# A change to a kernel

A Trainium2 kernel in raw Bass. Each change is traced through the code before it is run; then its result is given, and at the end why.

## The inputs

From the reference program:

~~~python
kernel_name = 'mk_adj_resnorm_d2_adj_256_1b742d'
_drawn_inputs = setup_inputs
def setup_inputs(seed: int = 0):
    np.random.seed(seed)
    _w = jnp.asarray
    def _rec_inputs():
        import jax
        import jax.numpy as jnp
        _gk = jax.random.key(seed)
        x = -0.0005207 + 1.001 * jax.random.normal(jax.random.fold_in(_gk, 1), (8192, 256), jnp.float32)
        _a = jax.random.bernoulli(jax.random.fold_in(_gk, 2), 0.00390625, (8192, 8192))
        _af = _a.astype(jnp.float32)
        _af = _af * jax.random.uniform(jax.random.fold_in(_gk, 3), (8192, 8192), jnp.float32, 0.05, 0.999999)
        adj = _af
        return x, adj
    x, adj = _rec_inputs()
    def _L0_gnn_setup():
        import jax, jax.numpy as jnp
        import numpy as np
        N = 8192
        D = 256
        DENSITY = 0.02
        key = jax.random.key(seed)
        k1, k2, k3, k4 = jax.random.split(key, 4)
        inputs = jax.random.normal(k1, (N, D), dtype=jnp.float32)
        vals = jax.random.uniform(k2, (N, N), dtype=jnp.float32, minval=0.1, maxval=1.0)
        mask = jax.random.uniform(k3, (N, N), dtype=jnp.float32) < DENSITY
        adj = jnp.where(mask, vals, 0.0)
        H_v = 0.1 * jax.random.normal(k4, (D, 1), dtype=jnp.float32)
        return {'inputs': inputs, 'adj': adj, 'H_v': H_v}
    _L0_gnn_all = _L0_gnn_setup()
    _L0_gnn_in = {k: v for k, v in _L0_gnn_all.items() if k in ('H_v', )}
    del _L0_gnn_all
    def _L1_gnn_setup():
        import jax, jax.numpy as jnp
        import numpy as np
        N = 8192
        D_IN = 256
        D_OUT = 256
        key = jax.random.key(seed)
        k1, k2, k3 = jax.random.split(key, 3)
        x = jax.random.normal(k1, (N, D_IN), dtype=jnp.float32)
        adj = jax.random.uniform(k2, (N, N), dtype=jnp.float32)
        W = jax.random.normal(k3, (D_OUT, D_IN), dtype=jnp.float32) * (1.0 / np.sqrt(D_IN))
        return {'x': x, 'adj': adj, 'W': W}
    _L1_gnn_all = _L1_gnn_setup()
    _L1_gnn_in = {k: v for k, v in _L1_gnn_all.items() if k in ('W', )}
    del _L1_gnn_all
    return {
        "x": x,
        "adj": adj,
        "L0_gnn_H_v": _L0_gnn_in["H_v"],
        "L1_gnn_W": _L1_gnn_in["W"],
    }
def setup_inputs(seed=0):
    import zlib
    import numpy as np
    out = dict(_drawn_inputs(seed))
    spreads = {}
    factors = {}
    for name, (base, spread) in spreads.items():
        noise = np.random.default_rng([zlib.crc32(name.encode()), seed]).standard_normal(out[name].shape)
        drawn = base * np.exp(spread * noise) if base else spread * noise
        out[name] = jnp.asarray(drawn.astype(out[name].dtype))
    for name, factor in factors.items():
        out[name] = (out[name] * factor).astype(out[name].dtype)
    return out
~~~

## The kernel

This version passes the check below. Parts that the changes do not touch are left out, as marked.

~~~python
from contextlib import ExitStack
import math
import concourse.bass as bass
from concourse import mybir
ALU = mybir.AluOpType
ACT = mybir.ActivationFunctionType
F32 = mybir.dt.float32
F16 = mybir.dt.float16
BF16 = mybir.dt.bfloat16
I32 = mybir.dt.int32
AX_X = mybir.AxisListType.X
P = 128
N = 8192
D = 256
NB = N // P
GROUP = 1024
TILES = GROUP // P
STEPS = N // GROUP
LOAD = 2048
LOADS = N // LOAD
SLOTS = 3
RING = 4
QUARTERS = 4
QUARTER = NB // QUARTERS
# ... lines 25 to 30 stand in the diff
    return SLOTS * r + off
def ahead(off, t, k, steps):
    more, k = divmod(k + steps, STEPS)
    return off + more, does(t, more), k
def does(t, lag):
    return t is None or 0 <= t + lag < NB
def graph_network(nc, x, adj, h_v, w, out):
    scores_row = nc.dram_tensor("scores_row", (NB, P), F32).ap()
    y_rows = nc.dram_tensor("y_rows", (N, ROW), F32).ap()
    x1_rows = nc.dram_tensor("x1_rows", (N, ROW), F32).ap()
    with ExitStack() as ctx:
        ident = ctx.enter_context(nc.sbuf_tensor("ident", [P, P], F32))
        least_sum = ctx.enter_context(nc.sbuf_tensor("least_sum", [P, 1], F32))
        attention_layer(nc, x, adj, h_v, scores_row, y_rows, ident, least_sum)
        convolution_layer(nc, adj, w, y_rows, x1_rows, out, ident, least_sum)
def attention_layer(nc, x, adj, h_v, scores_row, y_rows, ident, least_sum):
# ... lines 47 to 50 left out
    with ExitStack() as ctx:
        def sb(name, shape, dt):
            return ctx.enter_context(nc.sbuf_tensor(name, shape, dt))
        def sem(name):
            return ctx.enter_context(nc.semaphore(name))
        x_parts = sb("x_parts", [P, NB, 2, D], F16)
        scores = sb("scores", [P, N], F32)
# ... lines 58 to 82 left out
        ones = early[0:1, 3 * D:3 * D + P]
        squares = sb("squares", [P, QUARTERS], F32)
        top = sb("top", [P, 1], F32)
        small = sb("small", [1, 8], F32)
        gains = sb("gains", [P, 2], F32)
        turned = [ctx.enter_context(nc.psum_tensor(f"turned{i}", [P, GROUP], F32)) for i in range(2)]
        acc = [ctx.enter_context(nc.psum_tensor(f"acc{i}", [P, 2 * D], F32)) for i in range(SLOTS)]
        scores_turned, top_turned, spread = acc[1], acc[2][:, 0:P], acc[2][:, P:P + 2]
# ... lines 91 to 98 left out
        scores_in = [sem(f"scores_in{i}") for i in range(LOADS)]
        squared = sem("squared")
        topped = sem("topped")
        top_turn = sem("top_turn")
        bound_ready = sem("bound_ready")
        rooted = sem("rooted_bound")
        chain = sem("prepare_chain")
        gain_pair = sem("gain_pair")
        gain_spread = sem("gain_spread")
        gains_ready = sem("gains_ready")
        x_high = sem("x_high")
        x_low = sem("x_low")
        loaded = [sem(f"loaded{i}") for i in range(SLOTS * LOADS)]
# ... lines 112 to 136 left out
        PAIRS = STEPS // 2
        HIGH_BY_ACT = [k for k in range(1, STEPS, 2) if k not in HIGH_BY_DVE]
        LOW_BY_POOL = [k for k in range(1, STEPS, 2) if k not in LOW_BY_DVE]
        def periods(eng, period):
            for t in (-3, -2, -1, 0):
                period(0, t, t)
            with eng.Fori(0, 20) as r:
                for off in (1, 2, 3):
                    period(r, off, None)
            for t in (61, 62, 63, 64):
                period(0, t, t)
        def static_below(r, g, n):
            return isinstance(r, int) and g < n
        def await_dma_turned(eng, r, off, k):
            eng.wait_ge(dma_turned[k % RING], 32 * (2 * value(r, off) + k // RING + 1))
        def low_place(off, k):
            return logits[:, off % SLOTS, k * GROUP:k * GROUP + GROUP // 2].bitcast(F16)
        def await_part(eng, by_dve, dve_steps, by_other, other_steps, r, off, k):
# ... lines 155 to 171 left out
            def load(r, off, c):
                sp.dma_start(logits[:, off % SLOTS, c * LOAD:(c + 1) * LOAD],
                             adj[bass.ds(value(r, off) * P, P), c * LOAD:(c + 1) * LOAD]
                             ).then_inc(loaded[(off % SLOTS) * LOADS + c], 16)
# ... lines 176 to 241 left out
            def period(r, off, t):
                for k in range(STEPS):
                    o, there, _ = ahead(off, t, k, SCALE_AHEAD)
                    if there:
                        part = logits[:, o % SLOTS, k * GROUP:(k + 1) * GROUP]
                        if t == -2 and k % 2 == 0:
                            pool.wait_ge(scores_in[k // 2], 16)
                        pool.wait_ge(marked, STEPS * value(r, o) + k + 1)
                        pool.wait_ge(adj_summed, STEPS * value(r, o) + k + 1)
                        pool.tensor_tensor(part, part, scores[:, k * GROUP:(k + 1) * GROUP],
                                           ALU.mult).then_inc(scaled, 1)
                    o, there, kk = ahead(off, t, k, PARTS_AHEAD)
                    if there and kk in LOW_BY_POOL:
                        subtract_high(pool, r, o, kk).then_inc(low_by_pool, 1)
# ... lines 256 to 294 left out
            def period(r, off, t):
                for k in range(STEPS):
                    o, there, kk = ahead(off, t, k, MARK_AHEAD)
                    if there:
                        sum_adj(r, o, kk)
                    if t == -2 and k % 2 == 1:
                        x_high_part(k // 2)
                    o, there, kk = ahead(off, t, k, PE_AHEAD)
                    if there and kk % 2 == 0:
                        high_from_psum(r, o, kk)
                    o, there, kk = ahead(off, t, k, PARTS_AHEAD)
                    if there and kk in HIGH_BY_ACT:
                        to, of = make_high(act, r, o, kk)
                        act.activation(to, of, ACT.Copy).then_inc(high_by_act, 1)
                    o, there, kk = ahead(off, t, k, EXP_AHEAD)
                    if there:
                        exponentiate(r, o, kk)
            periods(act, period)
        @block.vector
        def _(dve):
# ... lines 315 to 355 left out
            def mark(r, off, k):
# ... lines 357 to 361 left out
                dve.tensor_scalar(absent[:, k % 2, :], logits[:, u, k * GROUP:(k + 1) * GROUP],
                                  0.0, MASKED, ALU.is_equal, ALU.mult).then_inc(marked, 1)
            def mask(r, off, k):
                u, g = off % SLOTS, STEPS * value(r, off) + k
                part = logits[:, u, k * GROUP:(k + 1) * GROUP]
# ... lines 367 to 372 left out
            def finish_max(r, off):
# ... lines 374 to 382 left out
                dve.tensor_scalar(exp_bias[:, u:u + 1], row_max[:, u:u + 1], -1.0, EXP_SHIFT,
                                  ALU.mult, ALU.add).then_inc(bias_ready, 1)
            def low_from_psum(r, off, k):
                dve.wait_ge(hi_ready, PAIRS * value(r, off) + k // 2 + 1)
                dve.tensor_tensor(wT_lo[:, k % RING, :], turned[k // 2 % 2][:, :],
                                  wT_hi[:, k % RING, :], ALU.subtract).then_inc(lo_ready, 1)
            def finish_block(r, off):
                u, b = off % SLOTS, value(r, off)
                def follows(ins, n):
                    ins.then_inc(tail, 1)
                    dve.wait_ge(tail, TAIL_STEPS * b + n)
# ... lines 394 to 415 left out
                dve.sem_inc(slots_free, 1)
            def period(r, off, t):
# ... lines 418 to 441 left out
        def _(pe):
            pe.wait_ge(ident_ready, 1)
            pe.wait_ge(scored, NB)
            pe.transpose(scores_turned[0:NB, 0:P], score_cols, ident[:, :]
                         ).then_inc(scores_turn, 1)
            pe.wait_ge(topped, 1)
            pe.transpose(top_turned[0:1, :], top[:, 0:1], ident[:, :]).then_inc(top_turn, 1)
            pe.wait_ge(gain_pair, 1)
            pe.matmul(spread, ones, small[:, 6:8], start=True, stop=True
                      ).then_inc(gain_spread, 1)
            def turn(r, off, k):
# ... lines 453 to 456 left out
                for i in range(TILES):
                    at = k * GROUP + i * P
                    mm = pe.transpose(turned[k // 2 % 2][:, i * P:(i + 1) * P],
                                      logits[:, off % SLOTS, at:at + P], ident[:, :])
                mm.then_inc(pe_turned, 1)
            def period(r, off, t):
                if does(t, 0):
# ... lines 464 to 466 left out
                for k in range(STEPS):
# ... lines 468 to 470 left out
                    if not does(t, 0):
                        continue
                    if k % 2 == 0:
                        pe.wait_ge(lo_ready, PAIRS * value(r, off) + k // 2 + 1)
                    else:
                        await_dma_turned(pe, r, off, k)
                    for i in range(TILES):
                        j = k * TILES + i
                        tile = slice(i * P, (i + 1) * P)
                        pe.matmul(acc[off % SLOTS][:, :], wT_hi[:, k % RING, tile],
                                  x_parts[:, j, :, :].rearrange("p a d -> p (a d)"),
                                  start=(j == 0), stop=(j == NB - 1), skip_group_check=True)
                        mm = pe.matmul(acc[off % SLOTS][:, D:2 * D], wT_lo[:, k % RING, tile],
                                       x_parts[:, j, 0, :], start=False, stop=(j == NB - 1),
                                       skip_group_check=True)
                    mm.then_inc(multiplied, 1)
# ... lines 487 to 497 stand in the diff
        def sem(name):
            return ctx.enter_context(nc.semaphore(name))
        w_in = sb("w_in", [P, 2, D], F32)
        w_square = sb("w_square", [P, 2, D], F32)
        w_norms = sb("w_norms", [P, 2], F32)
        extremes = sb("extremes", [P, 2], F32)
        small = sb("small1", [1, 8], F32)
# ... lines 505 to 520 stand in the diff
        chain = sem("gain_chain")
        extremes_ready = sem("extremes_ready")
        extremes_turn = sem("extremes_turn")
        bound_squared = sem("bound_squared")
        bound_ready = sem("bound_ready")
        gain_pair = sem("gain_pair1")
# ... lines 527 to 595 stand in the diff
            def follows(ins):
                links[0] += 1
# ... lines 598 to 696 stand in the diff
    PARTS_AHEAD, DMA_AHEAD, PE_AHEAD = 4, 3, 2
    with ExitStack() as ctx:
        def sb(name, shape, dt):
# ... lines 700 to 710 stand in the diff
        x1 = sb("x1_again", [P, SLOTS, ROW], F32)
        own = sb("own", [P, D], F32)
        carrier = sb("carrier1", [P, 1], F32)
        total_lo = sb("total_lo", [P, D], F32)
        total = sb("total", [P, D], F32)
# ... lines 716 to 720 left out
        root = sb("root1", [P, 1], F32)
        rstd = sb("rstd1", [P, 1], F32)
        result = sb("result", [P, SLOTS, D], F32)
        turned = [ctx.enter_context(nc.psum_tensor(f"a_turned{i}", [P, 2 * GROUP], F16)) for i in range(2)]
        acc = [ctx.enter_context(nc.psum_tensor(f"a_acc{i}", [P, 2 * D], F32)) for i in range(SLOTS)]
        loaded = [sem(f"a_loaded{i}") for i in range(SLOTS * LOADS)]
        x1_loaded = [sem(f"x1_loaded{i}") for i in range(SLOTS)]
        ident16_ready = sem("ident16_ready")
        topped = sem("a_topped")
# ... lines 730 to 740 left out
        rooted = sem("a_rooted")
        tail = sem("a_tail")
        slots_free = sem("a_slots_free")
        carried = sem("carried")
        stored = sem("stored")
        result_free = sem("result_free")
# ... lines 747 to 753 stand in the diff
                    period(r, off, None)
            for t in (61, 62, 63, 64):
                period(0, t, t)
        def transposed_by(eng, r, off, k):
            if k in BY_PE:
                eng.wait_ge(pe_turned, len(BY_PE) * value(r, off) + PE_ORDER.index(k) + 1)
            else:
                same = [j for j in BY_DMA if j % RING == k % RING]
                eng.wait_ge(dma_turned[k % RING],
                            16 * (len(same) * value(r, off) + same.index(k) + 1))
        block = ctx.enter_context(nc.Block())
        @block.sync
        def _(sp):
            sp.sem_inc(result_free, SLOTS)
            def load(r, off, c):
                sp.dma_start(rows[:, off % SLOTS, c * LOAD:(c + 1) * LOAD],
                             adj[bass.ds(value(r, off) * P, P), c * LOAD:(c + 1) * LOAD]
                             ).then_inc(loaded[(off % SLOTS) * LOADS + c], 16)
            def turn(r, off, k):
                g = STEPS * value(r, off) + k
                sp.wait_ge(lo_ready, g + 1)
                sp.sem_inc(carried, 1)
                if not (isinstance(r, int) and g < RING):
                    sp.wait_ge(multiplied, g - RING + 1)
                    sp.sem_inc(carried, 1)
                sp.dma_start_transpose(
                    aT[:, k % RING, :, :].rearrange("p a (t i) -> p (a t) i", i=P),
# ... lines 781 to 791 stand in the diff
                                 ).then_inc(x1_loaded[off % SLOTS], 16)
                for k in range(STEPS):
# ... lines 794 to 799 stand in the diff
                    if k == 5 and does(t, -1):
                        b = value(r, off - 1)
                        sp.wait_ge(tail, TAIL_STEPS * b + TAIL_STEPS)
                        sp.dma_start(out[bass.ds(b * P, P), :], result[:, (off - 1) % SLOTS, :]
                                     ).then_inc(stored, 16)
                if does(t, -1):
                    sp.wait_ge(stored, 16 * value(r, off))
                    sp.sem_inc(result_free, 1)
            periods(sp, period)
        @block.scalar
        def _(act):
            def high_part(r, off, k):
# ... lines 812 to 814 left out
                if not (isinstance(r, int) and g < RING):
                    transposed_by(act, r, off + (k - RING) // STEPS, (k - RING) % STEPS)
                act.activation(parts[:, k % RING, 0, :], rows[:, u, k * GROUP:(k + 1) * GROUP],
                               ACT.Copy, scale=scale[:, u:u + 1]).then_inc(hi_ready, 1)
            def evacuate(r, off, k):
# ... lines 820 to 822 left out
                if not (isinstance(r, int) and g < RING):
                    act.wait_ge(multiplied, g - RING + 1)
                act.activation(aT[:, k % RING, :, :].rearrange("p a j -> p (a j)"),
                               turned[BY_PE[k]][:, :], ACT.Copy).then_inc(evacuated, 1)
            def period(r, off, t):
                for k in range(STEPS):
                    o, there, kk = ahead(off, t, k, PARTS_AHEAD)
                    if there:
                        high_part(r, o, kk)
                    o, there, kk = ahead(off, t, k, PE_AHEAD)
                    if there and kk in BY_PE:
                        evacuate(r, o, kk)
                    if does(t, -1) and k == 3:
                        u, b = (off - 1) % SLOTS, value(r, off - 1)
                        act.wait_ge(totalled, b + 1)
                        act.wait_ge(x1_loaded[u], 16 * (r + (off - 1) // SLOTS + 1))
                        act.activation(message[:, u, :], total[:, :], ACT.Relu,
                                       scale=x1[:, u, D + 1:D + 2]).then_inc(message_ready, 1)
                    if does(t, -1) and k == 4:
                        act.wait_ge(varied, value(r, off - 1) + 1)
                        act.activation(root[:, :], mean_var[:, 1:2], ACT.Sqrt,
                                       bias=eps[:, 0:1]).then_inc(rooted, 1)
            periods(act, period)
        @block.vector
        def _(dve):
            dve.sem_inc(slots_free, SLOTS)
            dve.tensor_copy(ident16[:, :], ident[:, :]).then_inc(ident16_ready, 1)
            dve.memset(eps[:, :], EPS)
# ... lines 851 to 857 stand in the diff
                u, b = off % SLOTS, value(r, off)
# ... lines 859 to 865 stand in the diff
                follows(dve.tensor_scalar(top[:, u, 1:2].bitcast(I32), top[:, u, 0:1].bitcast(I32),
                                          0x7F800000, None, ALU.bitwise_and), 3)
                follows(dve.reciprocal(top[:, u, 2:3], top[:, u, 1:2]), 4)
                dve.tensor_scalar(inv_scale[:, u:u + 1], top[:, u, 1:2], 1.0 / X_TOP, None, ALU.mult)
                dve.tensor_scalar(scale[:, u:u + 1], top[:, u, 2:3], X_TOP, None,
                                  ALU.mult).then_inc(scale_ready, 1)
            def low_part(r, off, k):
# ... lines 873 to 875 left out
                dve.scalar_tensor_tensor(out=parts[:, k % RING, 1, :],
                                         in0=rows[:, u, k * GROUP:(k + 1) * GROUP],
                                         scalar=scale[:, u:u + 1], in1=parts[:, k % RING, 0, :],
                                         op0=ALU.mult, op1=ALU.subtract).then_inc(lo_ready, 1)
            def add_parts(r, off):
                u, b = off % SLOTS, value(r, off)
                hi = support[:, bass.ds(b, 1), 0, :].rearrange("p a d -> p (a d)")
                lo = support[:, bass.ds(b, 1), 1, :].rearrange("p a d -> p (a d)")
                dve.tensor_tensor(own[:, :], hi, lo, ALU.add).then_inc(tail, 1)
                dve.wait_ge(multiplied, STEPS * b + STEPS)
                dve.wait_ge(tail, TAIL_STEPS * b + 1)
                dve.scalar_tensor_tensor(out=total_lo[:, :], in0=acc[u][:, D:2 * D],
                                         scalar=inv_scale[:, u:u + 1], in1=own[:, :],
                                         op0=ALU.mult, op1=ALU.add).then_inc(tail, 1)
                dve.wait_ge(tail, TAIL_STEPS * b + 2)
                dve.scalar_tensor_tensor(out=total[:, :], in0=acc[u][:, 0:D],
                                         scalar=inv_scale[:, u:u + 1], in1=total_lo[:, :],
                                         op0=ALU.mult, op1=ALU.add).then_inc(totalled, 1)
            def add_residual(r, off):
                u, b = off % SLOTS, value(r, off)
                dve.wait_ge(message_ready, b + 1)
                dve.tensor_tensor(y[:, :], message[:, u, :], x1[:, u, 0:D],
                                  ALU.add).then_inc(tail, 1)
# ... lines 899 to 903 left out
            def normalise(r, off):
                u, b = off % SLOTS, value(r, off)
                dve.wait_ge(rooted, b + 1)
                dve.reciprocal(rstd[:, :], root[:, :]).then_inc(tail, 1)
                dve.wait_ge(tail, TAIL_STEPS * b + 5)
                dve.wait_ge(result_free, b + 1)
                dve.tensor_scalar(result[:, u, :], y[:, :], mean_var[:, 0:1], rstd[:, 0:1],
# ... lines 911 to 921 stand in the diff
                            add_parts(r, off - 1)
                        if k == 3:
# ... lines 924 to 930 stand in the diff
        def _(pe):
            pe.wait_ge(ident16_ready, 1)
            def turn(r, off, k):
                m = len(BY_PE) * value(r, off) + PE_ORDER.index(k)
                since = next(n for n in range(1, len(BY_PE) + 1)
                             if BY_PE[PE_ORDER[(PE_ORDER.index(k) - n) % len(BY_PE)]] == BY_PE[k])
                pe.wait_ge(lo_ready, STEPS * value(r, off) + k + 1)
                if not (isinstance(r, int) and m < since):
                    pe.wait_ge(evacuated, m - since + 1)
                for i in range(2 * TILES):
                    a, at = i // TILES, i % TILES * P
                    mm = pe.transpose(turned[BY_PE[k]][:, i * P:(i + 1) * P],
                                      parts[:, k % RING, a, at:at + P], ident16[:, :])
                mm.then_inc(pe_turned, 1)
# ... lines 945 to 949 left out
            def period(r, off, t):
                if does(t, 0):
                    pe.wait_ge(slots_free, value(r, off) + 1)
                for k in range(STEPS):
                    o, there, kk = ahead(off, t, k, PE_AHEAD)
                    if there and kk in BY_PE:
                        turn(r, o, kk)
                    if not does(t, 0):
                        continue
                    turned_by(r, off, k)
                    for i in range(TILES):
                        j = k * TILES + i
                        tile = slice(i * P, (i + 1) * P)
                        pe.matmul(acc[off % SLOTS][:, :], aT[:, k % RING, 0, tile],
                                  support[:, j, :, :].rearrange("p a d -> p (a d)"),
                                  start=(j == 0), stop=(j == NB - 1), skip_group_check=True)
                        mm = pe.matmul(acc[off % SLOTS][:, D:2 * D], aT[:, k % RING, 1, tile],
                                       support[:, j, 0, :], start=False, stop=(j == NB - 1),
                                       skip_group_check=True)
                    mm.then_inc(multiplied, 1)
# ... lines 970 to 985 left out
~~~

## The check

Each version is built for the chip and then run in the instruction-level simulator with its race detector on. The run must end, and the outputs must be finite and agree with the reference within bounds. A version can fail by a data race, a semaphore race, a deadlock, NaN or inf, wrong values, a read of memory that it has not written, or a refusal by the build. The simulator fills memory that was never written with NaN and refuses most reads of bytes that still belong to an earlier tile. The race detector takes semaphore waits and drains, with what follows from them, as order. Queue order serves between TensorE's matmuls and transposes, except in the row-tile case below; on another engine it does not order a compute instruction's write after an earlier compute instruction's read, whatever the distance. It also counts as data races, when nothing orders them, two engines on one PSUM bank and 32-partition quadrant, reads included; two matmuls from different row tiles of one tiling mode into one bank and quadrant; and two Pool instructions in which different Q7 cores both read or both write the same 16 partitions, the cores being counted from each operand's start partition. A wait on an engine's compute instruction covers its earlier compute instructions. Most reads of SBUF or PSUM bytes last written under another tensor's name are refused, padding included.

## Change 1, to the kernel above

~~~diff
--- before.py
+++ after.py
@@ -25,6 +25,7 @@
 EPS = 1e-5
 MASKED = -(2.0 ** 100)
 EXP_SHIFT = 15.0 * math.log(2.0)
+EARLY = 2
 X_TOP = 2.0 ** 14
 ROW = D + 4
 def value(r, off):
@@ -487,11 +488,20 @@
             periods(pe, period)
 def convolution_layer(nc, adj, w, y_rows, x1_rows, out, ident, least_sum):
     with ExitStack() as ctx:
-        support = ctx.enter_context(nc.sbuf_tensor("support", [P, NB, 2, D], F16))
-        prepare_support(nc, w, y_rows, x1_rows, ident, least_sum, support)
-        aggregate(nc, adj, x1_rows, out, ident, support)
-def prepare_support(nc, w, y_rows, x1_rows, ident, least_sum, support):
+        def sb(name, shape, dt):
+            return ctx.enter_context(nc.sbuf_tensor(name, shape, dt))
+        support = sb("support", [P, NB, 2, D], F16)
+        rows = sb("rows", [P, SLOTS, N], F32)
+        step_top = sb("step_top", [P, SLOTS, STEPS], F32)
+        prepare_support(nc, adj, w, y_rows, x1_rows, ident, least_sum, support, rows, step_top)
+        aggregate(nc, adj, x1_rows, out, ident, support, rows, step_top)
+def prepare_support(nc, adj, w, y_rows, x1_rows, ident, least_sum, support, rows, step_top):
     BUFS = 4
+    PAIR = 2
+    PAIRS = NB // PAIR
+    LOOPS = 5
+    LAST = 3 + LOOPS * BUFS
+    LATE = LOOPS * GROUP
     with ExitStack() as ctx:
         def sb(name, shape, dt):
             return ctx.enter_context(nc.sbuf_tensor(name, shape, dt))
@@ -505,16 +515,18 @@
         ones = sb("ones1", [1, P], F32)
         gains = sb("gains1", [P, 2], F32)
         wT = sb("wT", [P, 2, D], F32)
-        y = sb("y_again", [P, BUFS, ROW], F32)
-        root = sb("root", [P, BUFS, 2], F32)
-        dinv = sb("dinv", [P, BUFS, 2], F32)
-        x1 = sb("x1", [P, BUFS, ROW], F32)
-        x1T = sb("x1T", [P, BUFS, D], F32)
+        y = sb("y_again", [P, BUFS, PAIR, ROW], F32)
+        root = sb("root", [P, BUFS, PAIR, 2], F32)
+        dinv = sb("dinv", [P, BUFS, PAIR, 2], F32)
+        x1 = sb("x1", [P, BUFS, PAIR, ROW], F32)
+        x1T = sb("x1T", [P, BUFS, PAIR * D], F32)
         w_turned = ctx.enter_context(nc.psum_tensor("w_turned", [P, 2 * D], F32))
         extremes_turned = ctx.enter_context(nc.psum_tensor("extremes_turned", [P, 512], F32))
-        spread = ctx.enter_context(nc.psum_tensor("spread1", [P, 512], F32))
-        turned = [ctx.enter_context(nc.psum_tensor(f"x1_turned{i}", [P, 512], F32)) for i in range(2)]
-        product = [ctx.enter_context(nc.psum_tensor(f"product{i}", [P, 512], F32)) for i in range(2)]
+        spread = extremes_turned[:, 2 * P:2 * P + 2]
+        turned = [ctx.enter_context(nc.psum_tensor(f"x1_turned{i}", [P, PAIR * D], F32))
+                  for i in range(2)]
+        product = [ctx.enter_context(nc.psum_tensor(f"product{i}", [P, PAIR * D], F32))
+                   for i in range(BUFS)]
         w_loaded = sem("w_loaded")
         w_turn = sem("w_turn")
         w_ready = sem("w_ready")
@@ -527,69 +539,94 @@
         gain_spread = sem("gain_spread1")
         gains_ready = sem("gains_ready")
         loaded = [sem(f"y_loaded{i}") for i in range(BUFS)]
+        fetched = [sem(f"fetched{i}") for i in range(EARLY)]
         rooted = sem("rooted")
         inverted = sem("inverted")
         x1_ready = sem("x1_ready")
+        factors_ready = sem("factors_ready")
         x1_stored = [sem(f"x1_stored{i}") for i in range(BUFS)]
         turn_done = sem("turn_done")
         x1T_ready = sem("x1T_ready")
         product_done = sem("product_done")
         support_hi = sem("support_hi")
         support_lo = sem("support_lo")
-        def periods(eng, period):
+        def periods(eng, period, before={}):
             for t in (-2, -1, 0, 1, 2):
+                if t in before:
+                    before[t]()
                 period(0, t, t)
-            with eng.Fori(0, 13) as r:
+            with eng.Fori(0, LOOPS) as r:
                 for off in (3, 4, 5, 6):
                     period(r, off, None)
-            for t in range(55, NB):
+            for t in range(LAST, PAIRS):
                 period(0, t, t)
+        def has(t, lag):
+            return t is None or 0 <= t + lag < PAIRS
+        def pair_of(dram, m):
+            return dram[bass.ds(m * PAIR * P, PAIR * P), :].rearrange("(a p) d -> p a d", p=P)
+        def support_part(m, a, part):
+            return support[:, bass.ds(m * PAIR + a, 1), part, :].rearrange("p a d -> p (a d)")
         block = ctx.enter_context(nc.Block())
         @block.sync
         def _(sp):
             sp.dma_start(w_in[:, :, :], w.rearrange("(a p) d -> p a d", p=P)).then_inc(w_loaded, 16)
             def load(r, off):
-                b = BUFS * r + off
-                sp.dma_start(y[:, off % BUFS, :], y_rows[bass.ds(b * P, P), :]
+                sp.dma_start(y[:, off % BUFS, :, :], pair_of(y_rows, BUFS * r + off)
                              ).then_inc(loaded[off % BUFS], 16)
             def period(r, off, t):
+                m = BUFS * r + off
                 if t == -2:
                     for b in range(BUFS):
                         load(0, b)
-                if does(t, 2):
-                    b = BUFS * r + off + 2
-                    sp.wait_ge(x1_ready, b + 1)
-                    if does(t, 2 + BUFS):
+                if has(t, 2):
+                    u = (off + 2) % BUFS
+                    sp.wait_ge(x1_ready, m + 3)
+                    if has(t, 2 + BUFS):
                         load(r, off + 2 + BUFS)
-                    sp.dma_start(x1_rows[bass.ds(b * P, P), :], x1[:, (off + 2) % BUFS, :]
-                                 ).then_inc(x1_stored[(off + 2) % BUFS], 16)
+                    sp.wait_ge(factors_ready, m + 3)
+                    sp.dma_start(pair_of(x1_rows, m + 2), x1[:, u, :, :]
+                                 ).then_inc(x1_stored[u], 16)
+                if t is None and off - 3 < EARLY:
+                    i = off - 3
+                    sp.dma_start(rows[:, i, bass.ds(r * GROUP, GROUP)],
+                                 adj[i * P:(i + 1) * P, bass.ds(r * GROUP, GROUP)]
+                                 ).then_inc(fetched[i], 16)
+                if t in (LAST, LAST + 3):
+                    i = (t - LAST) // 3
+                    sp.dma_start(rows[:, i, LATE:], adj[i * P:(i + 1) * P, LATE:]
+                                 ).then_inc(fetched[i], 16)
             periods(sp, period)
             for i in range(BUFS):
-                sp.wait_ge(x1_stored[i], 16 * (NB // BUFS))
+                sp.wait_ge(x1_stored[i], 16 * (PAIRS // BUFS))
         @block.scalar
         def _(act):
-            act.wait_ge(bound_squared, 1)
-            act.activation(small[:, 3:4], small[:, 2:3], ACT.Sqrt).then_inc(bound_ready, 1)
-            def period(r, off, t):
-                b = BUFS * r + off
-                if does(t, 2):
+            def root_of_bound():
+                act.wait_ge(bound_squared, 1)
+                act.activation(small[:, 3:4], small[:, 2:3], ACT.Sqrt).then_inc(bound_ready, 1)
+            def period(r, off, t):
+                m = BUFS * r + off
+                if has(t, 2):
                     u = (off + 2) % BUFS
                     act.wait_ge(loaded[u], 16 * (r + (off + 2) // BUFS + 1))
                     if t is None or t + 2 >= BUFS:
-                        act.wait_ge(inverted, b + 2 - BUFS + 1)
-                    act.activation(root[:, u, :], y[:, u, D:D + 2], ACT.Sqrt).then_inc(rooted, 1)
-                if does(t, 1):
-                    act.wait_ge(turn_done, b + 2)
+                        act.wait_ge(inverted, m + 2 - BUFS + 1)
+                    act.activation(root[:, u, :, :], y[:, u, :, D:D + 2], ACT.Sqrt
+                                   ).then_inc(rooted, 1)
+                if has(t, 1):
+                    act.wait_ge(turn_done, m + 2)
                     if t is None or t + 1 >= BUFS:
-                        act.wait_ge(product_done, b + 1 - BUFS + 1)
-                    act.activation(x1T[:, (off + 1) % BUFS, :], turned[(off + 1) % 2][:, 0:D],
+                        act.wait_ge(product_done, m + 1 - BUFS + 1)
+                    act.activation(x1T[:, (off + 1) % BUFS, :], turned[(off + 1) % 2][:, :],
                                    ACT.Copy).then_inc(x1T_ready, 1)
-                if does(t, 0):
-                    act.wait_ge(product_done, b + 1)
-                    act.activation(support[:, bass.ds(b, 1), 0, :].rearrange("p a d -> p (a d)"),
-                                   product[off % 2][:, 0:D], ACT.Copy,
-                                   scale=x1[:, off % BUFS, D:D + 1]).then_inc(support_hi, 1)
-            periods(act, period)
+                if has(t, 0):
+                    act.wait_ge(product_done, m + 1)
+                    act.wait_ge(factors_ready, m + 1)
+                    for a in range(PAIR):
+                        ins = act.activation(support_part(m, a, 0),
+                                             product[off % BUFS][:, a * D:(a + 1) * D],
+                                             ACT.Copy, scale=x1[:, off % BUFS, a, D:D + 1])
+                    ins.then_inc(support_hi, 1)
+            periods(act, period, {0: root_of_bound})
         @block.vector
         def _(dve):
             links = [0]
@@ -598,99 +635,130 @@
                 ins.then_inc(chain, 1)
                 dve.wait_ge(chain, links[0])
             dve.memset(ones[:, :], 1.0)
+            dve.memset(x1[:, :, :, D + 2:], 0.0)
             dve.tensor_scalar(extremes[:, 1:2], least_sum[:, :], 1.0, None, ALU.add).then_inc(chain, 1)
             links[0] += 1
             dve.wait_ge(w_loaded, 16)
-            for m in range(2):
-                ins = dve.tensor_tensor_reduce(w_square[:, m, :], w_in[:, m, :], w_in[:, m, :],
-                                               1.0, 0.0, ALU.mult, ALU.add, w_norms[:, m:m + 1])
+            for i in range(2):
+                ins = dve.tensor_tensor_reduce(w_square[:, i, :], w_in[:, i, :], w_in[:, i, :],
+                                               1.0, 0.0, ALU.mult, ALU.add, w_norms[:, i:i + 1])
             follows(ins)
             follows(dve.reciprocal(extremes[:, 1:2], extremes[:, 1:2]))
             dve.tensor_reduce(extremes[:, 0:1], w_norms[:, :], AX_X, ALU.max
                               ).then_inc(extremes_ready, 1)
-            dve.wait_ge(w_turn, 1)
-            dve.tensor_copy(wT[:, :, :].rearrange("p a d -> p (a d)"), w_turned[:, :]
-                            ).then_inc(w_ready, 1)
-            dve.wait_ge(extremes_turn, 1)
-            follows(dve.tensor_reduce(small[:, 0:2], extremes_turned[0:1, 0:2 * P].rearrange(
-                "a (b p) -> a b p", b=2), AX_X, ALU.max))
-            follows(dve.tensor_tensor(small[:, 2:3], small[:, 0:1], small[:, 1:2], ALU.mult))
-            follows(dve.tensor_scalar(small[:, 2:3], small[:, 2:3], float(D), 2.0 ** -100,
-                                      ALU.mult, ALU.max))
-            dve.sem_inc(bound_squared, 1)
-            dve.wait_ge(bound_ready, 1)
-            follows(dve.tensor_scalar(small[:, 4:5].bitcast(I32), small[:, 3:4].bitcast(I32),
-                                      0x7F800000, None, ALU.bitwise_and))
-            follows(dve.reciprocal(small[:, 5:6], small[:, 4:5]))
-            dve.tensor_scalar(small[:, 7:8], small[:, 4:5], 1.0 / X_TOP, None, ALU.mult)
-            dve.tensor_scalar(small[:, 6:7], small[:, 5:6], X_TOP, None, ALU.mult
-                              ).then_inc(gain_pair, 1)
-            dve.wait_ge(gain_spread, 1)
-            dve.tensor_copy(gains[:, :], spread[:, 0:2]).then_inc(gains_ready, 1)
-            dve.wait_ge(gains_ready, 1)
-            def period(r, off, t):
-                b = BUFS * r + off
-                if does(t, 2):
+            def take_w():
+                dve.wait_ge(w_turn, 1)
+                dve.tensor_copy(wT[:, :, :].rearrange("p a d -> p (a d)"), w_turned[:, :]
+                                ).then_inc(w_ready, 1)
+            def find_gain():
+                dve.wait_ge(extremes_turn, 1)
+                follows(dve.tensor_reduce(small[:, 0:2], extremes_turned[0:1, 0:2 * P].rearrange(
+                    "a (b p) -> a b p", b=2), AX_X, ALU.max))
+                follows(dve.tensor_tensor(small[:, 2:3], small[:, 0:1], small[:, 1:2], ALU.mult))
+                follows(dve.tensor_scalar(small[:, 2:3], small[:, 2:3], float(D), 2.0 ** -100,
+                                          ALU.mult, ALU.max))
+                dve.sem_inc(bound_squared, 1)
+                dve.wait_ge(bound_ready, 1)
+                follows(dve.tensor_scalar(small[:, 4:5].bitcast(I32), small[:, 3:4].bitcast(I32),
+                                          0x7F800000, None, ALU.bitwise_and))
+                follows(dve.reciprocal(small[:, 5:6], small[:, 4:5]))
+                dve.tensor_scalar(small[:, 7:8], small[:, 4:5], 1.0 / X_TOP, None, ALU.mult)
+                dve.tensor_scalar(small[:, 6:7], small[:, 5:6], X_TOP, None, ALU.mult
+                                  ).then_inc(gain_pair, 1)
+                dve.wait_ge(gain_spread, 1)
+                dve.tensor_copy(gains[:, :], spread).then_inc(gains_ready, 1)
+                dve.wait_ge(gains_ready, 1)
+                for m in range(2):
+                    make_factors(m)
+            def make_factors(u):
+                dve.tensor_scalar(x1[:, u, :, D:D + 1], dinv[:, u, :, 0:1], gains[:, 0:1], None,
+                                  ALU.mult)
+                dve.tensor_scalar(x1[:, u, :, D + 1:D + 2], dinv[:, u, :, 0:1], gains[:, 1:2], None,
+                                  ALU.mult).then_inc(factors_ready, 1)
+            def period(r, off, t):
+                m = BUFS * r + off
+                if has(t, 2):
                     u = (off + 2) % BUFS
-                    dve.wait_ge(rooted, b + 3)
+                    dve.wait_ge(rooted, m + 3)
                     if t is None or t + 2 >= BUFS:
                         dve.wait_ge(x1_stored[u], 16 * (r + (off + 2) // BUFS))
-                        dve.wait_ge(turn_done, b + 2 - BUFS + 1)
-                        dve.wait_ge(support_hi, b + 2 - BUFS + 1)
-                    dve.reciprocal(dinv[:, u, :], root[:, u, :]).then_inc(inverted, 1)
-                    dve.wait_ge(inverted, b + 3)
-                    dve.tensor_scalar(x1[:, u, D:D + 2], gains[:, :], dinv[:, u, 0:1], None,
-                                      ALU.mult)
-                    dve.tensor_copy(x1[:, u, D + 2:D + 4], y[:, u, D + 2:D + 4])
-                    dve.tensor_scalar(x1[:, u, 0:D], y[:, u, 0:D], y[:, u, D + 2:D + 3],
-                                      dinv[:, u, 1:2], ALU.subtract, ALU.mult
-                                      ).then_inc(x1_ready, 1)
-                if does(t, 0):
-                    dve.wait_ge(support_hi, b + 1)
-                    hi = support[:, bass.ds(b, 1), 0, :].rearrange("p a d -> p (a d)")
-                    lo = support[:, bass.ds(b, 1), 1, :].rearrange("p a d -> p (a d)")
-                    dve.scalar_tensor_tensor(out=lo, in0=product[off % 2][:, 0:D],
-                                             scalar=x1[:, off % BUFS, D:D + 1], in1=hi,
-                                             op0=ALU.mult, op1=ALU.subtract).then_inc(support_lo, 1)
-            periods(dve, period)
+                        dve.wait_ge(turn_done, m + 2 - BUFS + 1)
+                        dve.wait_ge(support_hi, m + 2 - BUFS + 1)
+                    dve.reciprocal(dinv[:, u, :, :], root[:, u, :, :]).then_inc(inverted, 1)
+                    dve.wait_ge(inverted, m + 3)
+                    for a in range(PAIR):
+                        ins = dve.tensor_scalar(x1[:, u, a, 0:D], y[:, u, a, 0:D],
+                                                y[:, u, a, D + 2:D + 3], dinv[:, u, a, 1:2],
+                                                ALU.subtract, ALU.mult)
+                    ins.then_inc(x1_ready, 1)
+                    if t is None or t >= 0:
+                        make_factors(u)
+                if t == -2:
+                    take_w()
+                if has(t, 0):
+                    dve.wait_ge(support_hi, m + 1)
+                    for a in range(PAIR):
+                        ins = dve.scalar_tensor_tensor(
+                            out=support_part(m, a, 1), in0=product[off % BUFS][:, a * D:(a + 1) * D],
+                            scalar=x1[:, off % BUFS, a, D:D + 1], in1=support_part(m, a, 0),
+                            op0=ALU.mult, op1=ALU.subtract)
+                    ins.then_inc(support_lo, 1)
+                if t is None and 0 <= off - 6 + EARLY - 1 < EARLY:
+                    i = off - 6 + EARLY - 1
+                    dve.wait_ge(fetched[i], 16 * (r + 1))
+                    dve.tensor_reduce(step_top[:, i, bass.ds(r, 1)],
+                                      rows[:, i, bass.ds(r * GROUP, GROUP)],
+                                      AX_X, ALU.max, apply_absolute_value=True)
+            periods(dve, period, {0: find_gain})
+            for i in range(EARLY):
+                dve.wait_ge(fetched[i], 16 * (LOOPS + 1))
+                dve.tensor_reduce(step_top[:, i, LOOPS:], rows[:, i, LATE:].rearrange(
+                    "p (k j) -> p k j", j=GROUP), AX_X, ALU.max, apply_absolute_value=True)
         @block.tensor
         def _(pe):
             pe.wait_ge(w_loaded, 16)
             for k in range(2):
-                for m in range(2):
-                    mm = pe.transpose(w_turned[:, k * D + m * P:k * D + (m + 1) * P],
-                                      w_in[:, m, k * P:(k + 1) * P], ident[:, :])
+                for i in range(2):
+                    mm = pe.transpose(w_turned[:, k * D + i * P:k * D + (i + 1) * P],
+                                      w_in[:, i, k * P:(k + 1) * P], ident[:, :])
             mm.then_inc(w_turn, 1)
-            pe.wait_ge(extremes_ready, 1)
-            for i in range(2):
-                mm = pe.transpose(extremes_turned[0:1, i * P:(i + 1) * P], extremes[:, i:i + 1],
-                                  ident[:, :])
-            mm.then_inc(extremes_turn, 1)
-            pe.wait_ge(gain_pair, 1)
-            pe.matmul(spread[:, 0:2], ones[:, :], small[:, 6:8], start=True, stop=True
-                      ).then_inc(gain_spread, 1)
-            pe.wait_ge(w_ready, 1)
-            def period(r, off, t):
-                b = BUFS * r + off
-                if does(t, 1):
-                    pe.wait_ge(x1_ready, b + 2)
+            def turn_extremes():
+                pe.wait_ge(extremes_ready, 1)
+                for i in range(2):
+                    mm = pe.transpose(extremes_turned[0:1, i * P:(i + 1) * P], extremes[:, i:i + 1],
+                                      ident[:, :])
+                mm.then_inc(extremes_turn, 1)
+                pe.wait_ge(w_ready, 1)
+            def spread_gains():
+                pe.wait_ge(gain_pair, 1)
+                pe.matmul(spread, ones[:, :], small[:, 6:8], start=True, stop=True
+                          ).then_inc(gain_spread, 1)
+            def period(r, off, t):
+                m = BUFS * r + off
+                if has(t, 1):
+                    pe.wait_ge(x1_ready, m + 2)
                     if t is None or t + 1 >= 2:
-                        pe.wait_ge(x1T_ready, b + 1 - 2 + 1)
-                    for k in range(2):
-                        mm = pe.transpose(turned[(off + 1) % 2][:, k * P:(k + 1) * P],
-                                          x1[:, (off + 1) % BUFS, k * P:(k + 1) * P], ident[:, :])
+                        pe.wait_ge(x1T_ready, m)
+                    for a in range(PAIR):
+                        for k in range(2):
+                            at = a * D + k * P
+                            mm = pe.transpose(turned[(off + 1) % 2][:, at:at + P],
+                                              x1[:, (off + 1) % BUFS, a, k * P:(k + 1) * P],
+                                              ident[:, :])
                     mm.then_inc(turn_done, 1)
-                if does(t, 0):
-                    pe.wait_ge(x1T_ready, b + 1)
-                    if t is None or t >= 2:
-                        pe.wait_ge(support_lo, b - 2 + 1)
-                    for k in range(2):
-                        mm = pe.matmul(product[off % 2][:, 0:D],
-                                       x1T[:, off % BUFS, k * P:(k + 1) * P], wT[:, k, :],
-                                       start=(k == 0), stop=(k == 1))
+                if has(t, 0):
+                    pe.wait_ge(x1T_ready, m + 1)
+                    if t is None or t >= BUFS:
+                        pe.wait_ge(support_lo, m - BUFS + 1)
+                    for a in range(PAIR):
+                        for k in range(2):
+                            at = a * D + k * P
+                            mm = pe.matmul(product[off % BUFS][:, a * D:(a + 1) * D],
+                                           x1T[:, off % BUFS, at:at + P], wT[:, k, :],
+                                           start=(k == 0), stop=(k == 1))
                     mm.then_inc(product_done, 1)
-            periods(pe, period)
-def aggregate(nc, adj, x1_rows, out, ident, support):
+            periods(pe, period, {0: turn_extremes, 1: spread_gains})
+def aggregate(nc, adj, x1_rows, out, ident, support, rows, step_top):
     BY_PE = {2: 0, 4: 1, 7: 0}
     PE_ORDER = sorted(BY_PE)
     BY_DMA = [k for k in range(STEPS) if k not in BY_PE]
@@ -700,11 +768,9 @@
             return ctx.enter_context(nc.sbuf_tensor(name, shape, dt))
         def sem(name):
             return ctx.enter_context(nc.semaphore(name))
-        rows = sb("rows", [P, SLOTS, N], F32)
         parts = sb("parts", [P, RING, 2, GROUP], F16)
         aT = sb("aT", [P, RING, 2, GROUP], F16)
         ident16 = sb("ident16", [P, P], F16)
-        step_top = sb("step_top", [P, SLOTS, STEPS], F32)
         top = sb("row_top", [P, SLOTS, 3], F32)
         scale = sb("scale", [P, SLOTS], F32)
         inv_scale = sb("inv_scale", [P, SLOTS], F32)
@@ -747,7 +813,7 @@
         TAIL_STEPS = 6
         SCALING_STEPS = 4
         def periods(eng, period):
-            for t in (-2, -1, 0):
+            for t in (-1, 0):
                 period(0, t, t)
             with eng.Fori(0, 20) as r:
                 for off in (1, 2, 3):
@@ -781,11 +847,6 @@
                     parts[:, k % RING, :, :].rearrange("p a j -> p (a j)")
                 ).then_inc(dma_turned[k % RING], 16)
             def period(r, off, t):
-                if t == -2:
-                    for b in range(SLOTS):
-                        for c in range(LOADS):
-                            load(0, b, c)
-                    return
                 if does(t, 0):
                     sp.wait_ge(slots_free, value(r, off) + 1)
                     sp.dma_start(x1[:, off % SLOTS, :], x1_rows[bass.ds(value(r, off) * P, P), :]
@@ -794,6 +855,9 @@
                     o, there, kk = ahead(off, t, k, DMA_AHEAD)
                     if there and kk in BY_DMA:
                         turn(r, o, kk)
+                    if t == -1 and k >= STEPS - LOADS:
+                        for b in range(EARLY, SLOTS):
+                            load(0, b, k - (STEPS - LOADS))
                     if k % 2 == 1 and does(t, 0) and does(t, SLOTS):
                         sp.wait_ge(lo_ready, STEPS * value(r, off) + k + 1)
                         load(r, off + SLOTS, k // 2)
@@ -851,7 +915,8 @@
             def find_top(r, off, k):
                 u = off % SLOTS
                 if k % 2 == 0:
-                    dve.wait_ge(loaded[u * LOADS + k // 2], 16 * (r + off // SLOTS + 1))
+                    dve.wait_ge(loaded[u * LOADS + k // 2],
+                                16 * (r + off // SLOTS + (0 if u < EARLY else 1)))
                 dve.tensor_reduce(step_top[:, u, k:k + 1], rows[:, u, k * GROUP:(k + 1) * GROUP],
                                   AX_X, ALU.max, apply_absolute_value=True).then_inc(topped, 1)
             def find_scale(r, off):
@@ -859,7 +924,8 @@
                 def follows(ins, n):
                     ins.then_inc(scaling, 1)
                     dve.wait_ge(scaling, SCALING_STEPS * b + n)
-                dve.wait_ge(topped, STEPS * b + STEPS)
+                if not (isinstance(r, int) and b < EARLY):
+                    dve.wait_ge(topped, STEPS * (b - EARLY + 1))
                 follows(dve.tensor_reduce(top[:, u, 0:1], step_top[:, u, :], AX_X, ALU.max), 1)
                 follows(dve.tensor_scalar(top[:, u, 0:1], top[:, u, 0:1], 2.0 ** -100, None,
                                           ALU.max), 2)
@@ -911,11 +977,14 @@
                                   ALU.subtract, ALU.mult).then_inc(tail, 1)
                 dve.sem_inc(slots_free, 1)
             def period(r, off, t):
+                if t == -1:
+                    for b in range(EARLY):
+                        find_scale(0, b)
                 for k in range(STEPS):
                     o, there, kk = ahead(off, t, k, PARTS_AHEAD)
                     if there:
                         low_part(r, o, kk)
-                    if does(t, 2):
+                    if does(t, 2) and t != -1:
                         find_top(r, off + 2, k)
                     if does(t, -1):
                         if k == 2:
@@ -924,7 +993,7 @@
                             add_residual(r, off - 1)
                         if k == 4:
                             normalise(r, off - 1)
-                if does(t, 2):
+                if does(t, 2) and t != -1:
                     find_scale(r, off + 2)
             periods(dve, period)
         @block.tensor
~~~

### Trace

1. The diff, hunk by hunk.
- Adds `EARLY = 2`.
- `convolution_layer` now owns `rows` and `step_top` and hands them to both phases; `prepare_support` gets PAIR=2, PAIRS=32, LOOPS=5, LAST=23, LATE=5120.
- Only `y`, `root`, `dinv`, `x1` gain a PAIR axis, and `x1T` grows to `PAIR * D` columns; `spread` moves into `extremes_turned[:, 256:258]`; `turned` 2 banks, `product` 4 banks.
- New semaphores `fetched[0..1]`, `factors_ready`; `periods` gains `before` hooks; SP, ACT rewritten for pairs; early `adj` loads.
- DVE: new `memset(x1[:, :, :, D + 2:])`, `take_w`, `find_gain`, `make_factors`, early `step_top` reductions; PE rewritten with `turn_extremes`, `spread_gains`.
- `aggregate`: drops its own `rows`, `step_top` and period -2; slot 2 loads move to t=-1; `find_top`, `find_scale` counts shift; `find_scale(0,0)`, `(0,1)` run at t=-1.

2. Space. PSUM: `w_turned` 1 + `extremes_turned` 1 + `turned` 2 + `product` 4 = 8 banks of 2 KiB, exactly full. SBUF per partition: `support` 65536, `rows` 98304, `y` and `x1` 8320 each, `x1T` 8192, `w_in`, `w_square`, `wT` 2048 each, `ident`, `ones` 512 each, small items under 300: about 196,100 bytes, some 191.5 KiB, well under even the roughly 208 KiB that the skill's SBUF page gives.

3. Period coverage. Static t=-2..2, loop m=4r+off from 3 to 22, static 23..31. Pairs 0..31 are each made at t=m-2 (last t=29). Loads: 0..3 at t=-2 first, then pair t+6 up to 31 at t=25. `x1_stored[i]` gets 8 stores, 128 = `16 * (PAIRS // BUFS)`. Counts agree.

4. Does the prologue deadlock? DVE: t=-2 makes pair 0, `take_w`; t=-1 makes pair 1; then `find_gain` needs `extremes_turn`. PE: t=-1 needs `x1_ready>=1`, met; `turn_extremes` needs `extremes_ready` (DVE preamble) and `w_ready` (`take_w`), met. PE t=0 needs `x1_ready>=2`, `x1T_ready>=1` (ACT t=-1), met. ACT: t=-2 and t=-1 need `loaded[0]`, `loaded[1]`, `turn_done>=1`; then `root_of_bound` follows `bound_squared`. DVE posts `gain_pair`; PE `spread_gains` before t=1 answers with `gain_spread`. SP at t=-2 blocks on `factors_ready>=1` after issuing loads 0..4; pairs 2 and 3 are already in flight, and `find_gain` needs nothing later from SP. The cycle does not close.

5. `factors_ready` counts. `find_gain` gives 1 and 2 (slots 0, 1); t=0 makes pair 2 and gives 3, so pair m gives m+1. ACT waits `m + 1`, SP waits `m + 3` for pair m+2. Matching. `make_factors` reads `dinv` after `wait_ge(inverted, m + 3)` and `gains` after `gains_ready`.

6. DVE's own read of `x1[:, off % BUFS, a, D:D + 1]` as scalar: it follows `support_hi>=m+1`, which ACT posts after `factors_ready>=m+1`. Closed through ACT. The rewrite of those columns for pair m+4 at t=m+2 against DVE's read at t=m: the `support_lo` instruction at t=m precedes the reciprocal at t=m+1, and `wait_ge(inverted, ...)` covers it. ACT's read is closed by `support_hi, m + 2 - BUFS + 1`, SP's store by `x1_stored[u]`.

7. `dinv[u]` rewritten at t for pair t+2, last read by `make_factors` for pair t-2 at t-4 (or in `find_gain` for slots 0, 1, rewritten at t=2, 3). The `inverted` waits of the periods between cover those reads. `y[u]` reload follows `x1_ready, m + 3`, posted after both `tensor_scalar` reads and after `rooted`. Safe.

8. The memset of `x1[..., D+2:]` precedes chained instructions that DVE waits on; it writes the bytes the store reads, and the store waits `factors_ready`. The printed compute instructions of `aggregate` read of `x1` only `0:D` and `D + 1:D + 2`; lines 899 to 903 are left out.

9. Shared bank `extremes_turned`. DVE's reduce of columns 0..255 is under `follows`, before `gain_pair`; PE's matmul into 256:258 waits `gain_pair`; DVE's copy waits `gain_spread`. No two engines meet there.

10. `product` bank with two groups. a=0: start then accumulate into 0:256; a=1: start then accumulate into 256:512. The Trainium skill, "PSUM — Partial Sum Buffer", states that a first matmul clears bits, not data, and matmuls complete in program order; group 0 is finished before group 1 starts, so its sums stay. ACT reads after `product_done`, DVE after `support_hi`, PE rewrites at m+4 after `support_lo, m - BUFS + 1`. `turned[(m+1)%2]` is rewritten after `x1T_ready>=m`, the copy of pair m-1. Serial.

11. `fetched[i]` in the loop. SP issues the load of chunk r at off=3+i with `.then_inc(fetched[i], 16)`; DVE waits `16 * (r + 1)` at off=5+i (`off - 6 + EARLY - 1` is 0 at off=5, 1 at off=6). Can chunk r+1 be in flight while DVE still waits for 16(r+1)? For i=0, SP's next issue is at m=4r+7, after `x1_ready>=4r+10`, posted by DVE in period 4r+7, after its wait in period 4r+5. For i=1, issue at m=4r+8 needs `x1_ready>=4r+11` from DVE period 4r+8, after the wait at 4r+6. Ordered for r=0..3.

12. The late loads. `t in (LAST, LAST + 3)` = 23, 26. i=0 at t=23: SP has waited `x1_ready>=26`, DVE period 23, after the wait for 80 at m=21. i=1 at t=26: `x1_ready>=29`, after the wait at m=22. Final waits `16 * (LOOPS + 1)` = 96 each. Columns 0..5119 by five chunks, 5120..8191 late; `step_top[:, i, 5:]` is 3 columns against a [P,3,1024] view. No `fetched` semaphore is shared by two transfers in flight.

13. Crossing into `aggregate`. The early reductions carry no increment; `find_scale(0,0)` skips the `topped` wait and reads `step_top`, and ACT's `high_part` reads `rows` slots 0, 1. The order rests on the end of one `nc.Block()` and the start of the next. `support_lo` for pairs 28..31 is waited by nobody in the first block, yet `support` is read by PE and DVE in the second, and `x1_loaded` semaphores start fresh; that structure needs a drain and barrier at the block's end, whose code is not printed. The names `rows` and `step_top` are the same tensors in both blocks, so the name rule is met.

14. Removed period -2 took loads of blocks 0..2 and `find_top`/`find_scale` for block 0. `scaling` and `scale_ready` counts remain by block order 0, 1, 2. At t=-1, `low_part` for block 0 (k=4..7) follows both `find_scale` calls. Slot 2: loads c=0..3 at k=4..7 of t=-1, those of c=1..3 after turns needing only `lo_ready` of block 0.

15. `loaded` counts. t=0: off=2, u=2, 16·(0+0+1)=16, first load. r=0, off=1: block 3, u=0, 16·(0+1+0)=16, first load on that semaphore. Block 5: u=2, 16·(0+1+1)=32. Static t=61: block 63, u=0, 16·21=336; blocks 3..63 are 21 loads. `topped`: block 2 waits 8, block 63 waits 8·62=496; `find_top` runs for blocks 2..63, 62 times 8. Static b≥2 takes the wait; loop b always does. The waits in `high_part` and `low_part` (lines 812 to 814, 873 to 875) are left out; a wait there on `loaded` with the old count would hang.

16. Weighing. No printed count, bank or slot reuse fails. The riskiest new accesses are the shared `fetched[i]` semaphores, closed by `sp.wait_ge(x1_ready, m + 3)`, and the `step_top` read across the block boundary, resting on the block-end drain. Residual risks are the omitted waits and the register-indexed reduction. The version is expected to pass.

Verdict before the run: it passes the check (chance of passing: 72 in 100).

### Result

The version passed the check.

## Why change 1 passed

A near version failed with a data race:

~~~text
PsumBankConflict: PSUM bank conflict (core 0): DVE READ(product0) and the earlier Activation READ(product0) both use PSUM bank 5, partitions 0-31, and nothing orders them: the earlier instruction is Activation instruction #1489 and engine DVE is only synchronized with Activation instructions through #1488.
Prior Instruction I-4065 : ACT Activation out=[dt.float16@support_set+512:[[32768, 128], [1, 256]]] in=[dt.float32@product0_set+256:[[512, 128], [1, 256]], 0, dt.float32@x1_set+516:[[2080, 128], [1, 1]], 0] func=ActivationFunctionType.Copy  update:S[support_hi]++1
[cut]
~~~

From that version to this one (the hunks that bear on the fault; 5 others are left out):

~~~diff
--- before.py
+++ after.py
@@ -623,7 +623,8 @@
                     act.wait_ge(factors_ready, m + 1)
                     for a in range(PAIR):
-                        act.activation(support_part(m, a, 0), product[off % 2][:, a * D:(a + 1) * D],
-                                       ACT.Copy, scale=x1[:, off % BUFS, a, D:D + 1]
-                                       ).then_inc(support_hi, 1)
+                        ins = act.activation(support_part(m, a, 0),
+                                             product[off % BUFS][:, a * D:(a + 1) * D],
+                                             ACT.Copy, scale=x1[:, off % BUFS, a, D:D + 1])
+                    ins.then_inc(support_hi, 1)
             periods(act, period, {0: root_of_bound})
         @block.vector
@@ -696,8 +697,8 @@
                     take_w()
                 if has(t, 0):
+                    dve.wait_ge(support_hi, m + 1)
                     for a in range(PAIR):
-                        dve.wait_ge(support_hi, PAIR * m + a + 1)
                         ins = dve.scalar_tensor_tensor(
-                            out=support_part(m, a, 1), in0=product[off % 2][:, a * D:(a + 1) * D],
+                            out=support_part(m, a, 1), in0=product[off % BUFS][:, a * D:(a + 1) * D],
                             scalar=x1[:, off % BUFS, a, D:D + 1], in1=support_part(m, a, 0),
                             op0=ALU.mult, op1=ALU.subtract)
~~~

Pairing puts two results in one PSUM bank: each `product` tile is `[P, PAIR * D]` fp32, 512 columns, 2 KiB. Both ACT and DVE read it. The deciding rule is stated in the check and in the Trainium skill, "PSUM — Partial Sum Buffer": two engines must not be on one bank and quadrant unordered, reads and disjoint columns included.

The near version incremented `support_hi` after each `act.activation`, and DVE waited `dve.wait_ge(support_hi, PAIR * m + a + 1)`. For a=0 DVE could read columns 0 to 255 while ACT still read 256 to 511. The message fits: the prior instruction I-4065 reads `product0_set+256`, the a=1 copy, number #1489, and DVE is synchronized only through #1488, likely the a=0 copy. The kernel before the change was safe because each bank held one result and one ACT read.

This version increments once, `ins.then_inc(support_hi, 1)` after the loop over `a`, and DVE waits `dve.wait_ge(support_hi, m + 1)` before both of its reads. A wait on the last copy covers the first, so ACT has left the bank before DVE enters. PE's later rewrite waits on `support_lo`. On a chip the skill page gives such a collision an error status and wrong reads; not run here.

The trace in hindsight. Step 10 decided it: "ACT reads after `product_done`, DVE after `support_hi`". It did not spell out that the single increment follows both copies, and step 16 ranked `fetched[i]` and the `step_top` read as riskier than this bank, which is where the near version broke. Steps 8 and 15 rested on left-out lines, and step 13 on unprinted block-end behaviour. The pass settles these for the simulator: the omitted waits in `high_part` and `low_part` do not hang, the reads of `step_top`, `rows` and `support` across the block boundary were accepted as ordered, and the register-indexed reduction builds.

To carry over. When a change packs several results into one PSUM bank that two engines read, check that the second engine waits on the first engine's last access to that bank, not on its access to the same columns.
